# A change to a kernel

A Trainium2 kernel in raw Bass. Each change is traced through the code before it is run; then its result is given, and at the end why.

## The inputs

From the reference program:

~~~python
kernel_name = 'mk_adj_resnorm_d4_adj_r2_2fde83'
~~~

The reference program's inputs, by name, type and shape:

~~~text
x: float32 [16, 512, 128]
adj: float32 [512, 512]
L0_gnn_weight: float32 [128, 128]
L0_gnn_bias: float32 [128]
L1_gnn_w3_w: float32 [128, 256]
L1_gnn_w3_b: float32 [128]
L1_gnn_u3_w: float32 [128, 128]
L1_gnn_u3_b: float32 [128]
L1_gnn_w4_w: float32 [128, 256]
L1_gnn_w4_b: float32 [128]
L1_gnn_w5_w: float32 [128, 256]
L1_gnn_w5_b: float32 [128]
L1_gnn_u5_w: float32 [128, 128]
L1_gnn_u5_b: float32 [128]
L2_gnn_W: float32 [128, 128]
L2_gnn_b: float32 [128]
L3_gnn_W: float32 [2, 128, 128]
L3_gnn_e: float32 [1, 128]
L3_gnn_bias: float32 [128]
~~~

## The kernel

This version passes the check below. Parts that the changes do not touch are left out, as marked.

~~~python
from contextlib import ExitStack
import concourse.bass as bass
from concourse import mybir
P = 128
B, N, D = 16, 512, 128
T = N // P
STEPS = 5
EPS_NORM, EPS_LN = 1e-12, 1e-5
NEG = -9000000000000000.0
LOWEST = -3.0e38
COUNT_CAP = 200.0
F32 = mybir.dt.float32
F32R = mybir.dt.float32r
BF16 = mybir.dt.bfloat16
I32 = mybir.dt.int32
ALU = mybir.AluOpType
ACT = mybir.ActivationFunctionType
L0, L2, L3 = 0, STEPS + 1, STEPS + 2
UNITS = B * (STEPS + 3)
LAST = B * STEPS
BLOCK = 32
BLOCKS = P // BLOCK
AFTER = B * (STEPS + 1)
SWAPPED = [*range(B, LAST), *range(AFTER, AFTER + B)]
LAGS = {"turn": (0, 0, 0, 0), "add": (2, 1, None, None), "stats": (2, 1, 1, 1), "norm": (4, 3, 2, 2), "split": (5, 4, 12, None),
        "cross": (5, None, 10, None), "back": (6, None, 13, None)}
RING = 8
LAST_PROMPT = 10
IN_STEP = 10
SLOTS = UNITS + 1 + LAGS["norm"][3] + 1
def stage(u):
    return u // B
def is_step(u):
    return B <= u < AFTER
def is_inner(u):
    return B <= u < LAST
def turn_lag(u):
    if stage(u) == L0:
        return 2
    if not is_step(u):
        return 1
    k = u - LAST
    return 4 + k // 4 if k <= IN_STEP else k - 5
def lag(what, u):
    if what == "add" and B - 2 <= u < B:
        return 1
    if stage(u) == L0 and what in ("stats", "norm", "split", "cross", "back"):
        return LAGS[what][0] + max(0, u - LAST_PROMPT)
    return LAGS[what][0 if stage(u) == L0 else 1 if is_step(u) else stage(u) - L2 + 2]
NORMED = sorted((u for u in range(UNITS) if not is_inner(u)), key=lambda u: (u + turn_lag(u), -u))
ADDED = [*range(B - 3), B - 2, B - 3, B - 1]
SPLIT = sorted((u for u in NORMED if stage(u) != L3), key=lambda u: u + turn_lag(u) + lag("split", u))
def norms_at(s, what):
    return [u for u in NORMED if lag(what, u) is not None and u + turn_lag(u) + lag(what, u) == s]
def by_dve(n):
    return T // 2 if n <= LAST_PROMPT or is_step(n) and n - LAST >= IN_STEP - 2 else 0
SHARED = [u for u in NORMED if by_dve(u)]
HALVES = (slice(0, T // 2), slice(T // 2, T))
ADJ_AT = 9
BEFORE_AT = 2
OWNER_AT = 4
WEIGHTS_AT = 13
CHOSEN_AT = [B + 10 + 3 * k for k in range(T)]
LATE_AT = [at + 2 for at in CHOSEN_AT]
VALUE_AT = [at + 2 for at in CHOSEN_AT]
SUM_AT = VALUE_AT[-1] + 4
WHOLE_AT = SUM_AT + T + 1
L2_AT = WHOLE_AT + T + 3
assert L2_AT + T <= 4 * B
DIAG_AT = LAST
DIAG_EXP_AT = AFTER + 3
EXP_AT = AFTER + 5
INV_AT = EXP_AT + T
MIX_AT = EXP_AT + T + 1
assert MIX_AT + T <= UNITS - B
DOWN_AT = 1 + LAGS["cross"][2]
OUT_AT = 1 + LAGS["norm"][3]
def turns_at(s):
    found = []
    if s == ADJ_AT:
        found.append(("adj", 0))
    if MIX_AT <= s < MIX_AT + T:
        found.append(("mix", s - MIX_AT))
    found += [("back", u) for u in norms_at(s, "cross") if stage(u) == L0]
    if s == BEFORE_AT:
        found.append(("before", 0))
    if s == OWNER_AT:
        found.append(("owner", 0))
    if WEIGHTS_AT <= s < WEIGHTS_AT + 2:
        found.append(("weights", s - WEIGHTS_AT))
    if s in CHOSEN_AT:
        found.append(("chosen", CHOSEN_AT.index(s)))
    if s in VALUE_AT:
        found.append(("value", VALUE_AT.index(s)))
    found += [("result", u) for u in norms_at(s, "turn") if is_step(u)]
    return found
TURNS = [x for s in range(SLOTS) for x in turns_at(s)]
TURN_NO = {x: i for i, x in enumerate(TURNS)}
SWAP_LAG = 6
Z_BEHIND = 0
def swaps(u):
    return sum(v <= u and v % 2 == u % 2 for v in SWAPPED)
def swap_lag(u):
    return 3 if is_step(u) else DOWN_AT
def read_by_act(turn):
    return turn[0] == "back"
def reads(k):
    return sum(read_by_act(x) == read_by_act(TURNS[k]) for x in TURNS[:k + 1])
def nth(order, u):
    return order.index(u) + 1
def flat(v):
    return v.rearrange("p a n -> p (a n)")
def graph_layers(nc, x, adj, w0, b0, w3, b3, u3, ub3, w4, b4, w5, b5, u5, ub5, w2, b2, wl3, e, bl3, mix_dram, d_dram, swap_dram, out):
    with ExitStack() as ctx:
        def sb(name, shape, dt=F32):
            return ctx.enter_context(nc.sbuf_tensor(name, shape, dt))
        def sem(name):
            return ctx.enter_context(nc.semaphore(name))
        def bank(name):
            return ctx.enter_context(nc.psum_tensor(name, [P, N], F32))
        res = sb("res", [P, B, T, D])
        nat_hi = sb("nat_hi", [P, B, T, D], F32R)
        nat_lo = sb("nat_lo", [P, B, T, D], F32R)
        feat = sb("feat", [P, B, N])
        adj_hi = sb("adj_hi", [P, T, N], F32R)
        adj_lo = sb("adj_lo", [P, T, N], F32R)
        with nc.sbuf_tensor("mix", [P, T, N], F32) as mix:
            pass
        eye_hi = sb("eye_hi", [P, T, N], F32R)
        with nc.sbuf_tensor("chosen", [P, T, N], F32R) as chosen:
            pass
        with ExitStack() as again:
            _, d_cols = (again.enter_context(nc.sbuf_tensor(n, [P, w], F32)) for n, w in (("above_d_cols", (T - 1) * N), ("d_cols", N)))
        eye_lo = sb("eye_lo", [P, T, N], F32R)
        later = sb("later", [P, T, N])
        with nc.sbuf_tensor("rows", [P, T, N], F32) as rows:
            pass
        with nc.sbuf_tensor("share_rows", [P, 2, N], F32) as share_rows:
            pass
        feat_hi, feat_lo, reset_hi, reset_lo = (sb(n, [P, N], F32R) for n in ("feat_hi", "feat_lo", "reset_hi", "reset_lo"))
        agg_hi = sb("agg_hi", [P, 2, N], F32R)
        with nc.sbuf_tensor("agg_all", [P, 2, N], F32) as agg_all:
            pass
        agg_lo = sb("agg_lo", [P, 2, N], F32R)
        gate_r = sb("gate_r", [P, 2, N])
        gate_z = sb("gate_z", [P, 2, N])
        cand = sb("cand", [P, 2, N])
        W_R, W_ZR, W_H, U_GATE, U_CAND = range(5)
        w_hi = sb("w_hi", [P, 5, D], F32R)
        w_lo = sb("w_lo", [P, 5, D], F32R)
        W_L0, W_L2, W_L3, W_SELF = range(4)
        with ExitStack() as again:
            _, owner_hi, owner_lo = (again.enter_context(nc.sbuf_tensor(n, [P, w * P], t))
# ... lines 154 to 159 left out
        ident = sb("ident", [P, P])
        ones = sb("ones", [P, P])
        B_R, B_Z, B_H = range(3)
# ... lines 163 to 174 left out
        SHARE_DIAG, SHARE_REST = range(2)
        shares = sb("shares", [P, 2, T])
        before, upto = (gate_r[:, 1, i:i + 1] for i in range(2))
# ... lines 178 to 194 left out
        turn_ps = [bank(f"turn_ps{i}") for i in range(2)]
# ... lines 196 to 218 left out
        x_hi_made, x_lo_made = sem("x_hi_made"), sem("x_lo_made")
        agg_done, agg_hi_made, agg_lo_made = sem("agg_done"), sem("agg_hi_made"), sem("agg_lo_made")
        gate_done = sem("gate_done")
        z_done, cand_done = sem("z_done"), sem("cand_done")
        feat_hi_made, feat_lo_made = sem("feat_hi_made"), sem("feat_lo_made")
        r_made = sem("r_made")
        reset_made, reset_hi_made, reset_lo_made = sem("reset_made"), sem("reset_hi_made"), sem("reset_lo_made")
        z_made, cand_made = sem("z_made"), sem("cand_made")
        diff_made, move_made, state_made = sem("diff_made"), sem("move_made"), sem("state_made")
        turned = sem("turned")
        weighed = sem("weighed")
        swapped, swap_hi_made, swap_lo_made = sem("swapped"), sem("swap_hi_made"), sem("swap_lo_made")
        swap_out, swap_in = ([sem(f"{n}{i}") for i in range(2)] for n in ("swap_out", "swap_in"))
        turn_read, turn_read_act, rows_read = sem("turn_read"), sem("turn_read_act"), sem("rows_read")
        squared, length_made, shift_made = sem("squared"), sem("length_made"), sem("shift_made")
        seeded, bias_seeded, bits_set = sem("seeded"), sem("bias_seeded"), sem("bits_set")
        half_done, eps_added, last_normed = sem("half_done"), sem("eps_added"), sem("last_normed")
        mean_negated = sem("mean_negated")
        statted, aggregated = sem("statted"), sem("aggregated")
        rstd_made = sem("rstd_made")
        normed, normed_act = sem("normed"), sem("normed_act")
        split_hi_made, split_lo_made = sem("split_hi_made"), sem("split_lo_made")
        l2_hi_made, mix_hi_made = sem("l2_hi_made"), sem("mix_hi_made")
        def sums(n):
            return res[:, n % B, :, :] if n < AFTER else layer_ps[n % 4][:, :].rearrange("p (t d) -> p t d", t=T)
        def last_sums():
            one, two = layer_ps[(UNITS - 1) % 4], agg_ps[UNITS % 2]
            return [ps[:, :].rearrange("p (t d) -> p t d", t=T)[:, part, :] for ps, part in zip((one, two), HALVES)]
        def wait_normed(eng, u):
            if by_dve(u):
                eng.wait_ge(normed, nth(SHARED, u))
            if by_dve(u) < T:
                eng.wait_ge(normed_act, nth(NORMED, u))
        block = ctx.enter_context(nc.Block())
        @block.sync
        def _(sp):
            def col(v):
                return v.rearrange("(d o) -> d o", o=1)
            def row(v):
                return v.rearrange("(o d) -> o d", o=1)
            def load_x(b):
                sp.dma_start(res[:, b, :, :], x[b].rearrange("(p t) d -> p t d", t=T)).then_inc(x_in[b], 16)
            for t in range(T):
                if t == T // 2:
# ... lines 263 to 279 left out
            sp.dma_start(e_last[:, :], e[0:1, P - 1:P].to_broadcast([P, 1])).then_inc(param_in, 16)
            for b in range(5, B):
                load_x(b)
            sp.wait_ge(eye_lo_made, T)
            sp.dma_start(adj_hi[:, :, :].bitcast(F32), eye_hi[:, :, :].bitcast(F32)).then_inc(adj_copied, 16)
            sp.dma_start(adj_lo[:, :, :].bitcast(F32), eye_lo[:, :, :].bitcast(F32)).then_inc(adj_copied, 16)
            cells = mix_dram.rearrange("n m -> (n m)")[0:N * N:N + 1].rearrange("(p t) -> p t", t=T)
            def swap(u):
                sp.wait_ge(swapped, nth(SWAPPED, u))
                sp.dma_start(swap_dram[u % B], cand[:, u % 2, :]).then_inc(swap_out[u % 2], 16)
            def swap_back(u):
                sp.wait_ge(swap_out[u % 2], 16 * swaps(u))
                if swaps(u) > 1:
                    sp.wait_ge(swap_in[u % 2], 16 * BLOCKS * (swaps(u) - 1))
                if u >= AFTER:
                    sp.wait_ge(turn_read, reads(TURN_NO["result", u - B]))
                blocks = swap_dram[u % B].rearrange("(a i) (k q d) -> a q i k d", a=BLOCKS, q=BLOCKS, k=T)
                for j in range(BLOCKS):
                    part = slice(j * BLOCK, (j + 1) * BLOCK)
                    if u < AFTER:
                        to = nat_lo[part, u % B, :, :].rearrange("i k (a d) -> i k a d", a=BLOCKS).bitcast(F32)
                        sp.dma_start(to, blocks[:, j].rearrange("a i k d -> i k a d")).then_inc(swap_in[u % 2], 16)
                    else:
                        to = feat[part, u % B, :].rearrange("d (k q i) -> d k q i", k=T, q=BLOCKS)
                        rows_of = swap_dram[u % B].rearrange("(q d) (k a i) -> a d k q i", q=BLOCKS, k=T, a=BLOCKS)
                        sp.dma_start(to, rows_of[j]).then_inc(swap_in[u % 2], 16)
            def slot(s):
                for u in SWAPPED:
                    if u + swap_lag(u) == s:
                        swap(u)
                for u in SWAPPED:
                    if u + swap_lag(u) + 1 == s:
                        swap_back(u)
                if s - 1 in VALUE_AT:
                    k = VALUE_AT.index(s - 1)
                    sp.wait_ge(max_made, k + 1)
                    sp.dma_start(mix_dram.rearrange("(p t) m -> p t m", t=T)[:, k, :], mix[:, k, :]).then_inc(mix_stored, 16)
                k = s - LATE_AT[-1] - 1
                if 0 <= k < T:
                    sp.wait_ge(late_added, T)
                    if k:
                        sp.wait_ge(rows_again, 16 * k)
                    sp.dma_start(later[:, k, :], adj.rearrange("(p t) m -> t p m", t=T)[k]).then_inc(rows_again, 16)
                if s == LATE_AT[-1] + 1:
                    sp.dma_start(w_all[:, W_SELF, :], wl3[0]).then_inc(last_in, 16)
                    sp.dma_start(w_all[:, W_L3, :], wl3[1]).then_inc(last_in, 16)
                if s == SUM_AT + 2:
                    sp.wait_ge(const_made, consts)
                    sp.wait_ge(mix_stored, 16 * T)
                    sp.dma_start(diag[:, :], cells, allow_slow_non_contiguous=True).then_inc(diag_in, 16)
                if s == WHOLE_AT + 3:
                    sp.wait_ge(d_stored, 16)
                    sp.wait_ge(turned, TURN_NO["value", T - 1] + 1)
                    sp.dma_start(d_cols[:, :], d_dram[0:1, :].to_broadcast([P, N])).then_inc(d_cols_in, 16)
                if s == L2_AT:
                    sp.wait_ge(diag_in, 16)
                    sp.dma_start(cells, lowest[:, :], allow_slow_non_contiguous=True).then_inc(diag_cut, 16)
                k = s - L2_AT - T
                if 0 <= k < T:
                    sp.wait_ge(diag_cut, 16)
                    sp.wait_ge(l2_lo_made, T)
                    sp.dma_start(later[:, k, :], mix_dram.rearrange("(p t) m -> t p m", t=T)[k]).then_inc(mix_loaded, 16)
                if s == INV_AT + 1:
                    sp.wait_ge(mix_loaded, 16 * T)
                    sp.wait_ge(shares_made, 2)
                    sp.dma_start(mix_dram[0:2].rearrange("a (t p) -> p a t", p=P), shares[:, :, :],
                                 allow_slow_non_contiguous=True).then_inc(shares_stored, 16)
                if s == INV_AT + 3:
                    sp.wait_ge(shares_stored, 16)
                    sp.wait_ge(gate_done, AFTER)
                    sp.wait_ge(cand_done, AFTER - B)
                    sp.dma_start(share_rows[:, :, :], mix_dram[0:2, :].rearrange("(o a) n -> o a n", o=1)
                                 .to_broadcast([P, 2, N])).then_inc(share_rows_in, 16)
                u = s - OUT_AT
                if UNITS - B <= u < UNITS - 1:
                    wait_normed(sp, u)
                    sp.dma_start(out[u % B].rearrange("(p t) d -> p t d", t=T), res[:, u % B, :, :]).then_inc(stored, 16)
            for s in range(SLOTS):
                slot(s)
            sp.wait_ge(last_normed, 1)
            sp.dma_start(out[B - 1].rearrange("(p t) d -> p t d", t=T), res[:, B - 1, :, :]).then_inc(stored, 16)
            sp.wait_ge(stored, 16 * B)
        PARAMS = 15 * 16
        @block.scalar
        def _(act):
            act.wait_ge(const_made, consts)
            act.activation(exp_sum[:, 0:1], neg[:, :], ACT.Sigmoid)
            for t in range(T):
                if t == 1:
                    act.wait_ge(x_in[0], 16)
                    act.activation(nat_hi[:, 0, :, :], res[:, 0, :, :], ACT.Copy).then_inc(x_hi_made, 1)
                act.wait_ge(eye_turned, t + 1)
                act.activation(eye_hi[:, :, t * P:(t + 1) * P], prep_ps[t][:, :].rearrange("p (k i) -> p k i", k=T),
                               ACT.Copy).then_inc(eye_hi_made, 1)
            for b in range(1, 3):
                act.wait_ge(x_in[b], 16)
                act.activation(nat_hi[:, b, :, :], res[:, b, :, :], ACT.Copy).then_inc(x_hi_made, 1)
            def norm(n, first, end):
                i = NORMED.index(n)
                act.wait_ge(rstd_made, i + 1)
                act.wait_ge(shift_made, i + 1)
                summed = sums(n)
                for t in range(first, end):
                    last = act.activation(res[:, n % B, t, :], summed[:, t, :], ACT.Identity,
                                          scale=rstd[:, i % RING, t:t + 1], bias=shift[:, i % RING, t:t + 1])
                if end == T:
                    last.then_inc(normed_act, 1)
            def slot(s):
                u = s - 2
                if is_step(u):
                    act.wait_ge(z_done, u - B + 1)
                    if u >= B + 2:
                        act.wait_ge(move_made, u - B - 1)
                    act.activation(gate_z[:, u % 2, :], gate_ps[u % 2][:, :], ACT.Sigmoid,
                                   bias=bias[:, B_Z:B_Z + 1]).then_inc(z_made, 1)
                for n in norms_at(s, "split"):
                    if stage(n) != L3:
                        wait_normed(act, n)
                        act.activation(nat_hi[:, n % B, :, :], res[:, n % B, :, :], ACT.Copy).then_inc(split_hi_made, 1)
                for n in norms_at(s, "back"):
                    if stage(n) == L0:
                        k = TURN_NO["back", n]
                        act.wait_ge(turned, k + 1)
                        act.activation(feat[:, n, :], turn_ps[k % 2][:, :], ACT.Copy).then_inc(turn_read_act, 1)
                for n in norms_at(s, "norm"):
                    if stage(n) == L0:
                        norm(n, by_dve(n), T)
                if s < UNITS - B:
                    act.wait_ge(agg_done, s + 1)
                    if s >= 2:
                        act.wait_ge(gate_done, s - 1)
                    act.activation((agg_hi if is_step(s) else agg_all)[:, s % 2, :], agg_ps[s % 2][:, :],
                                   ACT.Copy).then_inc(agg_hi_made, 1)
                k = s - MIX_AT
                if 0 <= k < T:
                    n = TURN_NO["mix", k]
                    act.wait_ge(turned, n + 1)
                    act.wait_ge(agg_done, AFTER)
                    act.activation(adj_hi[:, k, :], turn_ps[n % 2][:, :], ACT.Copy).then_inc(mix_hi_made, 1)
                if s == DIAG_EXP_AT:
                    act.wait_ge(diag_less_max, 1)
# ... lines 421 to 433 left out
                    if is_step(u - 2):
                        act.wait_ge(reset_lo_made, u - 2 - B + 1)
                    act.activation(gate_r[:, u % 2, :], gate_ps[u % 2][:, :], ACT.Sigmoid,
                                   bias=bias[:, B_R:B_R + 1]).then_inc(r_made, 1)
                if is_step(s):
                    if s == B:
                        act.wait_ge(turned, TURN_NO["adj", 0] + 1)
                    if s > B:
                        act.wait_ge(gate_done, s)
                    act.wait_ge(turn_read_act, min(s - B + 1, B) if s < 2 * B else B)
                    if s >= 2 * B:
                        act.wait_ge(state_made, s - 2 * B + 1)
                    act.activation(feat_hi[:, :], feat[:, s % B, :], ACT.Copy).then_inc(feat_hi_made, 1)
                for n in norms_at(s, "norm"):
                    if by_dve(n) == 0 and B <= n < UNITS - 1:
                        norm(n, 0, T // 2)
                u = s - 1
                if is_step(u):
                    act.wait_ge(reset_made, u - B + 1)
                    if u > B:
                        act.wait_ge(cand_done, u - B)
                    act.activation(reset_hi[:, :], gate_r[:, u % 2, :], ACT.Copy).then_inc(reset_hi_made, 1)
                u = s - SWAP_LAG
                if is_inner(u):
                    act.wait_ge(swap_in[u % 2], 16 * BLOCKS * swaps(u))
                    act.activation(flat(nat_hi[:, u % B, :, :]), flat(nat_lo[:, u % B, :, :]).bitcast(F32),
                                   ACT.Copy).then_inc(swap_hi_made, 1)
                for n in norms_at(s, "norm"):
                    if stage(n) != L0 and n < UNITS - 1:
# ... lines 463 to 469 left out
                if s < B:
# ... lines 471 to 473 left out
                    if s >= 4:
                        act.wait_ge(rows_read, nth(ADDED, s - 4))
                    act.activation(layer_ps[s % 4][:, :].rearrange("p (t d) -> p t d", t=T),
                                   bias_rows[:, C_L0:C_L0 + 1, :].to_broadcast([P, T, D]), ACT.Copy).then_inc(bias_seeded, 1)
                if s + 3 < B:
                    act.wait_ge(x_in[s + 3], 16)
                    act.activation(nat_hi[:, s + 3, :, :], res[:, s + 3, :, :], ACT.Copy).then_inc(x_hi_made, 1)
                if s == ADJ_AT:
                    n = TURN_NO["adj", 0]
                    act.wait_ge(turned, n + 1)
                    act.wait_ge(adj_copied, 32)
                    for k in range(T):
# ... lines 486 to 526 left out
        def _(pool):
            steps = [0]
            def link(ins):
                steps[0] += 1
                ins.then_inc(chain_pool, 1)
                pool.wait_ge(chain_pool, steps[0])
# ... lines 533 to 543 left out
            pool.iota(kcol_int[:, :], [[1, 1]], base=1, channel_multiplier=1).then_inc(const_made, 1)
            pool.wait_ge(const_made, consts)
            def slot(s):
                u = s - SWAP_LAG - 1
                if is_inner(u):
                    pool.wait_ge(swap_hi_made, u - B + 1)
                    pool.wait_ge(agg_hi_made, s + 1)
                    pool.tensor_tensor(flat(nat_lo[:, u % B, :, :]), flat(nat_lo[:, u % B, :, :]).bitcast(F32),
                                       flat(nat_hi[:, u % B, :, :]).bitcast(F32), ALU.subtract).then_inc(swap_lo_made, 1)
                for n in norms_at(s, "back"):
                    if stage(n) == L2:
                        pool.wait_ge(share_rows_in, 16)
                        pool.wait_ge(swap_in[n % 2], 16 * BLOCKS * swaps(n))
                        if s < UNITS:
                            pool.wait_ge(agg_done, s + 1)
                        pool.tensor_tensor(feat[:, n % B, :], feat[:, n % B, :], share_rows[:, SHARE_DIAG, :],
                                           ALU.mult).then_inc(weighed, 1)
                if s == 2:
                    pool.wait_ge(param_in, PARAMS)
                    for i, at in enumerate((RAW_W4, RAW_W3, RAW_W5)):
                        link(pool.tensor_tensor(folded[:, i, :], raw[:, at:at + D], raw[:, at + D:at + 2 * D], ALU.add))
                    for i, a, b in ((B_R, 1, 3), (B_Z, 0, 3), (B_H, 2, 4)):
                        pool.tensor_tensor(bias[:, i:i + 1], bias_raw[:, a:a + 1], bias_raw[:, b:b + 1], ALU.add)
                    pool.tensor_tensor(folded[:, 1, :], folded[:, 1, :], folded[:, 0, :], ALU.subtract).then_inc(folded_made, 1)
                for n in norms_at(s, "turn"):
                    if stage(n) == L0:
                        r = length[:, n % 4, :]
                        pool.wait_ge(squared, T * (n + 1))
                        link(pool.tensor_scalar(r, r, EPS_NORM ** 2, None, ALU.max))
                        pool.tensor_tensor(r, r, half[:, :], ALU.pow).then_inc(length_made, 1)
                for n in norms_at(s, "stats"):
                    i = NORMED.index(n)
                    if n >= UNITS - 2:
                        pool.wait_ge(eps_added, n - UNITS + 3)
                        pool.tensor_tensor(rstd[:, i % RING, :], mean_var[:, i % RING, :, 1], half[:, :],
                                           ALU.pow).then_inc(rstd_made, 1)
                        if n == UNITS - 2:
                            pool.wait_ge(mean_negated, 1)
                            pool.wait_ge(rstd_made, i + 1)
                            pool.tensor_tensor(shift[:, i % RING, :], shift[:, i % RING, :], rstd[:, i % RING, :],
                                               ALU.mult).then_inc(shift_made, 1)
                        continue
                    pool.wait_ge(aggregated, i + 1)
                    r = mean_var[:, i % RING, :, 1]
                    back = shift[:, i % RING, :]
                    link(pool.tensor_scalar(back, mean_var[:, i % RING, :, 0], -1.0, None, ALU.mult))
                    link(pool.tensor_scalar(r, r, EPS_LN, None, ALU.add))
                    pool.tensor_tensor(rstd[:, i % RING, :], r, half[:, :], ALU.pow).then_inc(rstd_made, 1)
                    pool.wait_ge(rstd_made, i + 1)
                    pool.tensor_tensor(back, back, rstd[:, i % RING, :], ALU.mult).then_inc(shift_made, 1)
                if s == SUM_AT + T:
                    pool.wait_ge(row_sum_made, T)
                    link(pool.tensor_scalar(row_sum[:, :], row_sum[:, :], 1.0, None, ALU.add))
                    pool.tensor_tensor(row_d[:, :], row_sum[:, :], half[:, :], ALU.pow).then_inc(row_d_made, 1)
                if s == DIAG_AT:
                    pool.wait_ge(max_made, T)
                    pool.wait_ge(diag_in, 16)
                    pool.tensor_tensor(diag[:, :], diag[:, :], row_max[:, :], ALU.add).then_inc(diag_less_max, 1)
# ... lines 602 to 604 left out
        def _(dve):
            steps = [0]
            def link(ins):
                steps[0] += 1
                ins.then_inc(chain_dve, 1)
                dve.wait_ge(chain_dve, steps[0])
            def last_norm(i):
# ... lines 612 to 630 left out
                dve.tensor_tensor(res[:, B - 1, :, :], res[:, B - 1, :, :],
                                  rstd[:, i % RING, :, None].to_broadcast([P, T, D]), ALU.mult).then_inc(last_normed, 1)
            def x_lo(b):
                dve.wait_ge(x_hi_made, b + 1)
                dve.tensor_tensor(nat_lo[:, b, :, :], res[:, b, :, :], nat_hi[:, b, :, :].bitcast(F32),
                                  ALU.subtract).then_inc(x_lo_made, 1)
            dve.memset(zeros[:, :].bitcast(F32), 0.0).then_inc(zeros_made, 1)
            def mask_rows(t):
                dve.wait_ge(adj_in[t], 16)
                dve.tensor_scalar(mask[:, t * N:(t + 1) * N], rows[:, t, :], 0.0, None, ALU.is_gt).then_inc(mask_made, 1)
            for t in range(T):
# ... lines 642 to 647 left out
                dve.tensor_tensor(eye_lo[:, :, cols], prep_ps[t][:, :].rearrange("p (k i) -> p k i", k=T),
                                  eye_hi[:, :, cols].bitcast(F32), ALU.subtract).then_inc(eye_lo_made, 1)
            x_lo(1)
            x_lo(2)
            mask_rows(2)
            mask_rows(3)
            def slot(s):
                def turn_of(*key):
                    dve.wait_ge(turned, TURN_NO[key] + 1)
                    return turn_ps[TURN_NO[key] % 2]
                for n in norms_at(s, "cross"):
                    if stage(n) == L2:
                        wait_normed(dve, n)
                        if n - 2 >= AFTER:
                            dve.wait_ge(swap_out[n % 2], 16 * swaps(n - 2))
                        dve.transpose(cand[:, n % 2, :], flat(res[:, n % B, :, :])).then_inc(swapped, 1)
                if s == BEFORE_AT + 1:
                    link(dve.tensor_copy(kk, kk_int))
                    link(dve.tensor_copy(kcol[:, :], kcol_int[:, :]))
                    dve.tensor_copy(before[:, :], turn_of("before", 0)[:, 0:1]).then_inc(turn_read, 1)
                    dve.wait_ge(turn_read, reads(TURN_NO["before", 0]))
                    link(dve.tensor_tensor(upto[:, :], before[:, :], count[:, T * N - 1:T * N], ALU.add))
                    link(dve.tensor_scalar(owner, kk, before[:, 0:1], None, ALU.is_gt))
# ... lines 671 to 676 left out
                if s == OWNER_AT + 1:
# ... lines 678 to 680 left out
                    dve.scalar_tensor_tensor(out=owner_lo[:, :], in0=ps, scalar=e_col[:, 0:1],
                                             in1=owner_hi[:, :].bitcast(F32), op0=ALU.mult,
                                             op1=ALU.subtract).then_inc(turn_read, 1)
                k = s - WEIGHTS_AT - 1
                if 0 <= k < 2:
# ... lines 686 to 689 left out
                    dve.tensor_tensor(w_lo[:, w, :], ps[:, 0:cols].rearrange("p (a d) -> p a d", d=D),
                                      w_hi[:, w, :].bitcast(F32), ALU.subtract).then_inc(turn_read, 1)
                if s - 1 in CHOSEN_AT:
                    k = CHOSEN_AT.index(s - 1)
                    dve.tensor_scalar(chosen[:, k, :], turn_of("chosen", k)[:, :], kcol[:, 0:1], None,
                                      ALU.is_equal).then_inc(turn_read, 1)
                if s - 1 in VALUE_AT:
                    k = VALUE_AT.index(s - 1)
                    dve.wait_ge(late_added, k + 1)
                    dve.tensor_tensor_reduce(out=mix[:, k, :], in0=mix[:, k, :], in1=turn_of("value", k)[:, :],
                                             scale=1.0, scalar=LOWEST, op0=ALU.add, op1=ALU.max,
                                             accum_out=row_max[:, k:k + 1]).then_inc(turn_read, 1)
                    dve.wait_ge(turn_read, reads(TURN_NO["value", k]))
                    dve.tensor_scalar(row_max[:, k:k + 1], row_max[:, k:k + 1], -1.0, None, ALU.mult).then_inc(max_made, 1)
# ... lines 704 to 768 left out
                if is_step(s):
                    dve.wait_ge(feat_hi_made, s - B + 1)
                    dve.tensor_tensor(feat_lo[:, :], feat[:, s % B, :], feat_hi[:, :].bitcast(F32),
                                      ALU.subtract).then_inc(feat_lo_made, 1)
                u = s - 1
                if is_step(u):
                    dve.wait_ge(reset_hi_made, u - B + 1)
                    dve.tensor_tensor(reset_lo[:, :], gate_r[:, u % 2, :], reset_hi[:, :].bitcast(F32),
                                      ALU.subtract).then_inc(reset_lo_made, 1)
                u = s - 2
                if is_step(u):
# ... lines 780 to 782 left out
                for n in norms_at(s, "stats"):
# ... lines 784 to 787 left out
                    if is_step(n):
                        dve.wait_ge(turn_read, reads(TURN_NO["result", n]))
                    elif n < B:
                        dve.wait_ge(rows_read, nth(ADDED, n))
                    else:
                        dve.wait_ge(gate_done, n + 1)
# ... lines 794 to 797 left out
                    for t in range(T):
                        last = dve.bn_aggr(mean_var[:, i % RING, t, :], stats[:, i % 4, t, :])
                    last.then_inc(aggregated, 1)
                    if n == UNITS - 2:
                        mean, var = (mean_var[:, i % RING, :, j] for j in range(2))
                        dve.wait_ge(aggregated, i + 1)
                        dve.tensor_scalar(var, var, EPS_LN, None, ALU.add).then_inc(eps_added, 1)
                        dve.tensor_scalar(shift[:, i % RING, :], mean, -1.0, None, ALU.mult).then_inc(mean_negated, 1)
                for n in norms_at(s, "split"):
                    if stage(n) != L3:
                        dve.wait_ge(split_hi_made, nth(SPLIT, n))
                        dve.tensor_tensor(nat_lo[:, n % B, :, :], res[:, n % B, :, :],
                                          nat_hi[:, n % B, :, :].bitcast(F32), ALU.subtract).then_inc(split_lo_made, 1)
                k = s - MIX_AT
                if 0 <= k < T:
                    dve.wait_ge(mix_hi_made, k + 1)
                    dve.tensor_tensor(adj_lo[:, k, :], turn_ps[TURN_NO["mix", k] % 2][:, :],
                                      adj_hi[:, k, :].bitcast(F32), ALU.subtract).then_inc(turn_read, 1)
                if s + 3 < B:
                    x_lo(s + 3)
                if s == ADJ_AT:
                    dve.wait_ge(adj_hi_made, 1)
                    for k in range(T):
                        own = slice(k * P, (k + 1) * P)
                        last = dve.tensor_tensor(adj_lo[:, k, own], turn_ps[TURN_NO["adj", 0] % 2][:, own],
                                                 adj_hi[:, k, own].bitcast(F32), ALU.subtract)
                    last.then_inc(turn_read, 1)
                if s == 0:
                    dve.wait_ge(const_made, consts)
                    dve.wait_ge(mask_made, T)
                    dve.tensor_tensor_scan(count, mask, cap[:, 0:1].to_broadcast([P, T * N]), 0.0, ALU.add,
                                           ALU.min).then_inc(counted, 1)
                if s in LATE_AT:
                    k = LATE_AT.index(s)
# ... lines 832 to 838 left out
                if 0 <= k < T:
# ... lines 840 to 843 left out
                    dve.wait_ge(l2_whole, 2 * k + 1)
                    dve.tensor_tensor(later[:, k, own], later[:, k, own], ident[:, :], ALU.add).then_inc(l2_whole, 1)
                k = s - L2_AT
                if 0 <= k < T:
                    dve.wait_ge(l2_hi_made, k + 1)
                    dve.scalar_tensor_tensor(out=eye_lo[:, k, :], in0=later[:, k, :],
                                             scalar=row_d[:, k:k + 1], in1=eye_hi[:, k, :].bitcast(F32), op0=ALU.mult,
                                             op1=ALU.subtract).then_inc(l2_lo_made, 1)
                k = s - L2_AT + 1
                if 0 <= k < T:
# ... lines 854 to 875 left out
        def _(pe):
# ... lines 877 to 882 left out
            def turn_rows(to, m, k):
                for t in range(T):
                    last = pe.transpose(to[:, t * P:(t + 1) * P], m[:, t, k:k + T * (P - 1) + 1:T], ident[:, :])
                return last
            def turn_chunk(t):
                pe.wait_ge(adj_in[t], 16)
                for k in range(T):
                    block = prep_ps[t][:, k * P:(k + 1) * P]
                    last = pe.transpose(block, rows[:, t, k:k + T * (P - 1) + 1:T], ident[:, :])
                    if k == t:
                        last = pe.matmul(block, ident[:, :], ident[:, :], start=False, stop=True,
                                         skip_group_check=True)
                last.then_inc(eye_turned, 1)
            def first_sums(half, part):
                cols = slice(half * (N // 2), (half + 1) * (N // 2))
                x, m = (nat_lo if part == 1 else nat_hi), (eye_lo if part == 2 else eye_hi)
                for k in range(T):
                    last = pe.matmul(agg_ps[0][:, cols], x[:, 0, k, :], m[:, k, cols], start=part == 0 and k == 0,
                                     stop=part == 2 and k == T - 1)
                return last
# ... lines 903 to 918 left out
            def product(ps, w, hi, lo, start, stop, lo_made=None, count=0):
                pe.matmul(ps, w_hi[:, w, :], hi, start=start, stop=False, skip_group_check=True)
                pe.matmul(ps, w_lo[:, w, :], hi, start=False, stop=False, skip_group_check=True)
                if lo_made is not None:
                    pe.wait_ge(lo_made, count)
                return pe.matmul(ps, w_hi[:, w, :], lo, start=False, stop=stop, skip_group_check=True)
            def by_rows(ps, m, w, stop):
                for t in range(T):
                    last = pe.matmul(ps[:, t * P:(t + 1) * P], m[:, t * P:(t + 1) * P], w_all[:, w, :], start=False,
                                     stop=stop, skip_group_check=True)
                return last
# ... lines 930 to 961 left out
            def candidate(u):
                if u >= B + 2:
                    pe.wait_ge(cand_made, u - 2 - B + 1)
                else:
                    pe.wait_ge(rows_read, nth(ADDED, u - 2))
                product(cand_ps[u % 2][:, :], W_H, agg_hi[:, u % 2, :], agg_lo[:, u % 2, :], True, False)
            def update_gate(u):
                pe.wait_ge(r_made, u - B + 1)
                product(gate_ps[u % 2][:, :], W_ZR, agg_hi[:, u % 2, :], agg_lo[:, u % 2, :], False,
                        True).then_inc(z_done, 1)
            def slot(s):
                if 0 < s < UNITS:
                    if s < B:
                        pe.wait_ge(x_lo_made, s + 1)
                    elif 2 * B <= s < AFTER:
                        pe.wait_ge(swap_lo_made, s - 2 * B + 1)
                    else:
                        pe.wait_ge(split_lo_made, nth(SPLIT, s - B))
                    if is_step(s - 2):
                        pe.wait_ge(agg_lo_made, s - 2 - B + 1)
                    elif s >= 2:
                        pe.wait_ge(agg_hi_made, s - 1)
                    if s == B:
                        pe.wait_ge(turn_read, reads(TURN_NO["adj", 0]))
                    if s == AFTER:
                        pe.wait_ge(l2_lo_made, T)
                    m_hi, m_lo = (adj_hi, adj_lo) if is_step(s) or stage(s) == L3 else (eye_hi, eye_lo)
                    b, ps = s % B, agg_ps[s % 2][:, :]
                    for k in range(T):
                        if s == AFTER + B:
                            pe.wait_ge(turn_read, reads(TURN_NO["mix", k]))
                        pe.matmul(ps, nat_hi[:, b, k, :], m_hi[:, k, :], start=(k == 0), stop=False)
                        pe.matmul(ps, nat_hi[:, b, k, :], m_lo[:, k, :], start=False, stop=False)
                        last = pe.matmul(ps, nat_lo[:, b, k, :], m_hi[:, k, :], start=False, stop=(k == T - 1))
                        if k == Z_BEHIND and is_step(s - 2):
                            update_gate(s - 2)
                    last.then_inc(agg_done, 1)
                u = s - 2
                if is_step(u):
# ... lines 1001 to 1006 left out
                if is_step(u):
                    if is_step(u - 2):
                        pe.wait_ge(z_made, u - 2 - B + 1)
                    else:
                        pe.wait_ge(rows_read, nth(ADDED, u - 4))
                    if u == B:
                        pe.wait_ge(turn_read, reads(TURN_NO["weights", 1]))
                    pe.wait_ge(feat_hi_made, u - B + 1)
                    product(gate, U_GATE, feat_hi[:, :], feat_lo[:, :], True, False, feat_lo_made, u - B + 1)
                    pe.wait_ge(agg_hi_made, u + 1)
                    product(gate, W_R, *parts, False, True, agg_lo_made, u - B + 1).then_inc(gate_done, 1)
                    if u >= B + 2:
                        candidate(u)
                elif 0 <= u < UNITS:
                    layer(u)
                for kind, i in turns_at(s):
                    k = TURN_NO[kind, i]
                    to = turn_ps[k % 2]
                    if k >= 2:
                        if read_by_act(TURNS[k - 2]):
                            pe.wait_ge(turn_read_act, reads(k - 2))
                        if k - 1 > sum(map(read_by_act, TURNS[:k - 1])):
                            pe.wait_ge(turn_read, sum(not read_by_act(x) for x in TURNS[:k - 1]))
                    if kind == "result":
                        pe.wait_ge(state_made, i - B + 1)
                        for t in range(T):
                            last = pe.transpose(to[:, t * P:(t + 1) * P], feat[:, i % B, t * P:(t + 1) * P], ident[:, :])
                    elif kind == "back":
                        wait_normed(pe, i)
                        for t in range(T):
                            last = pe.transpose(to[:, t * P:(t + 1) * P], res[:, i % B, t, :], ident[:, :])
                    elif kind == "adj":
                        for k in range(T):
                            last = pe.transpose(to[:, k * P:(k + 1) * P], rows[:, k, k:k + T * (P - 1) + 1:T], ident[:, :])
                    elif kind == "mix":
                        pe.wait_ge(exp_made, T)
                        last = turn_rows(to, later, i)
                    elif kind == "before":
                        pe.wait_ge(counted, 1)
                        last = pe.matmul(to[:, 0:1], tri, count[:, T * N - 1:T * N], start=True, stop=True)
# ... lines 1047 to 1060 left out
                    elif kind == "value":
                        pe.wait_ge(turn_read, reads(TURN_NO["chosen", i]))
                        pe.matmul(to[:, :], owner_hi[:, :], chosen[:, i, :], start=True, stop=False)
                        last = pe.matmul(to[:, :], owner_lo[:, :], chosen[:, i, :], start=False, stop=True)
                    last.then_inc(turned, 1)
                u = s - 1
                if B <= u < B + 2:
# ... lines 1068 to 1070 left out
_INS = ['x', 'adj', 'L0_gnn_weight', 'L0_gnn_bias', 'L1_gnn_w3_w', 'L1_gnn_w3_b', 'L1_gnn_u3_w', 'L1_gnn_u3_b',
        'L1_gnn_w4_w', 'L1_gnn_w4_b', 'L1_gnn_w5_w', 'L1_gnn_w5_b', 'L1_gnn_u5_w', 'L1_gnn_u5_b', 'L2_gnn_W',
        'L2_gnn_b', 'L3_gnn_W', 'L3_gnn_e', 'L3_gnn_bias']
def kernel(**inputs):
# ... lines 1075 to 1079 left out
    for name in _INS:
        a = np.ascontiguousarray(inputs[name])
        arrays[f"in_{name}"] = a
        args.append(nc.dram_tensor(f"in_{name}", a.shape, mybir.dt.from_np(a.dtype), kind="ExternalInput").ap())
    args.append(nc.dram_tensor("mix_rows", (N, N), F32, kind="Internal").ap())
    args.append(nc.dram_tensor("d_cols_row", (1, N), F32, kind="Internal").ap())
    args.append(nc.dram_tensor("state_blocks", (B, P, N), F32, kind="Internal").ap())
    args.append(nc.dram_tensor("out", (B, N, D), F32, kind="ExternalOutput").ap())
# ... lines 1088 to 1091 left out
~~~

## The check

Each version is built for the chip and then run in the instruction-level simulator with its race detector on. The run must end, and the outputs must be finite and agree with the reference within bounds. A version can fail by a data race, a semaphore race, a deadlock, NaN or inf, wrong values, a read of memory that it has not written, or a refusal by the build. The simulator fills memory that was never written with NaN and refuses most reads of bytes that still belong to an earlier tile.

## Change 1, to the kernel above

~~~diff
--- before.py
+++ after.py
@@ -81,7 +81,6 @@
         found.append(("adj", 0))
     if MIX_AT <= s < MIX_AT + T:
         found.append(("mix", s - MIX_AT))
-    found += [("back", u) for u in norms_at(s, "cross") if stage(u) == L0]
     if s == BEFORE_AT:
         found.append(("before", 0))
     if s == OWNER_AT:
@@ -102,10 +101,9 @@
     return sum(v <= u and v % 2 == u % 2 for v in SWAPPED)
 def swap_lag(u):
     return 3 if is_step(u) else DOWN_AT
-def read_by_act(turn):
-    return turn[0] == "back"
 def reads(k):
-    return sum(read_by_act(x) == read_by_act(TURNS[k]) for x in TURNS[:k + 1])
+    return k + 1
+STAGED_HIGH = 8
 def nth(order, u):
     return order.index(u) + 1
 def flat(v):
@@ -131,6 +129,8 @@
             pass
         with ExitStack() as again:
             _, d_cols = (again.enter_context(nc.sbuf_tensor(n, [P, w], F32)) for n, w in (("above_d_cols", (T - 1) * N), ("d_cols", N)))
+        with nc.sbuf_tensor("late_staged", [P, 2, N], F32) as late_staged:
+            pass
         eye_lo = sb("eye_lo", [P, T, N], F32R)
         later = sb("later", [P, T, N])
         with nc.sbuf_tensor("rows", [P, T, N], F32) as rows:
@@ -140,6 +140,8 @@
         feat_hi, feat_lo, reset_hi, reset_lo = (sb(n, [P, N], F32R) for n in ("feat_hi", "feat_lo", "reset_hi", "reset_lo"))
         agg_hi = sb("agg_hi", [P, 2, N], F32R)
         with nc.sbuf_tensor("agg_all", [P, 2, N], F32) as agg_all:
+            pass
+        with nc.sbuf_tensor("early_staged", [P, 2, N], F32) as early_staged:
             pass
         agg_lo = sb("agg_lo", [P, 2, N], F32R)
         gate_r = sb("gate_r", [P, 2, N])
@@ -229,7 +231,9 @@
         weighed = sem("weighed")
         swapped, swap_hi_made, swap_lo_made = sem("swapped"), sem("swap_hi_made"), sem("swap_lo_made")
         swap_out, swap_in = ([sem(f"{n}{i}") for i in range(2)] for n in ("swap_out", "swap_in"))
-        turn_read, turn_read_act, rows_read = sem("turn_read"), sem("turn_read_act"), sem("rows_read")
+        turn_read, rows_read = sem("turn_read"), sem("rows_read")
+        back_swapped, x_low_made, back_low_made = sem("back_swapped"), sem("x_low_made"), sem("back_low_made")
+        back_out, back_in = ([sem(f"{n}{i}") for i in range(2)] for n in ("back_out", "back_in"))
         squared, length_made, shift_made = sem("squared"), sem("length_made"), sem("shift_made")
         seeded, bias_seeded, bits_set = sem("seeded"), sem("bias_seeded"), sem("bits_set")
         half_done, eps_added, last_normed = sem("half_done"), sem("eps_added"), sem("last_normed")
@@ -239,6 +243,8 @@
         normed, normed_act = sem("normed"), sem("normed_act")
         split_hi_made, split_lo_made = sem("split_hi_made"), sem("split_lo_made")
         l2_hi_made, mix_hi_made = sem("l2_hi_made"), sem("mix_hi_made")
+        def staged(n):
+            return (early_staged if n <= STAGED_HIGH else late_staged)[:, n % 2, :]
         def sums(n):
             return res[:, n % B, :, :] if n < AFTER else layer_ps[n % 4][:, :].rearrange("p (t d) -> p t d", t=T)
         def last_sums():
@@ -286,6 +292,8 @@
             cells = mix_dram.rearrange("n m -> (n m)")[0:N * N:N + 1].rearrange("(p t) -> p t", t=T)
             def swap(u):
                 sp.wait_ge(swapped, nth(SWAPPED, u))
+                if u < 2 * B:
+                    sp.wait_ge(back_in[u % 2], 16 * BLOCKS * ((u - B) // 2 + 1))
                 sp.dma_start(swap_dram[u % B], cand[:, u % 2, :]).then_inc(swap_out[u % 2], 16)
             def swap_back(u):
                 sp.wait_ge(swap_out[u % 2], 16 * swaps(u))
@@ -303,7 +311,24 @@
                         to = feat[part, u % B, :].rearrange("d (k q i) -> d k q i", k=T, q=BLOCKS)
                         rows_of = swap_dram[u % B].rearrange("(q d) (k a i) -> a d k q i", q=BLOCKS, k=T, a=BLOCKS)
                         sp.dma_start(to, rows_of[j]).then_inc(swap_in[u % 2], 16)
+            def back(n):
+                sp.wait_ge(back_swapped, n + 1)
+                sp.dma_start(swap_dram[n], staged(n)).then_inc(back_out[n % 2], 16)
+            def back_to_rows(n):
+                sp.wait_ge(back_out[n % 2], 16 * (n // 2 + 1))
+                if n >= 2:
+                    sp.wait_ge(back_in[n % 2], 16 * BLOCKS * (n // 2))
+                rows_of = swap_dram[n].rearrange("(q d) (k a i) -> a d k q i", q=BLOCKS, k=T, a=BLOCKS)
+                for j in range(BLOCKS):
+                    to = feat[j * BLOCK:(j + 1) * BLOCK, n, :].rearrange("d (k q i) -> d k q i", k=T, q=BLOCKS)
+                    sp.dma_start(to, rows_of[j]).then_inc(back_in[n % 2], 16)
             def slot(s):
+                for n in norms_at(s, "cross"):
+                    if stage(n) == L0:
+                        back(n)
+                for n in norms_at(s - 1, "cross"):
+                    if stage(n) == L0:
+                        back_to_rows(n)
                 for u in SWAPPED:
                     if u + swap_lag(u) == s:
                         swap(u)
@@ -396,11 +421,6 @@
                     if stage(n) != L3:
                         wait_normed(act, n)
                         act.activation(nat_hi[:, n % B, :, :], res[:, n % B, :, :], ACT.Copy).then_inc(split_hi_made, 1)
-                for n in norms_at(s, "back"):
-                    if stage(n) == L0:
-                        k = TURN_NO["back", n]
-                        act.wait_ge(turned, k + 1)
-                        act.activation(feat[:, n, :], turn_ps[k % 2][:, :], ACT.Copy).then_inc(turn_read_act, 1)
                 for n in norms_at(s, "norm"):
                     if stage(n) == L0:
                         norm(n, by_dve(n), T)
@@ -440,7 +460,8 @@
                         act.wait_ge(turned, TURN_NO["adj", 0] + 1)
                     if s > B:
                         act.wait_ge(gate_done, s)
-                    act.wait_ge(turn_read_act, min(s - B + 1, B) if s < 2 * B else B)
+                    if s < 2 * B:
+                        act.wait_ge(back_in[s % 2], 16 * BLOCKS * ((s - B) // 2 + 1))
                     if s >= 2 * B:
                         act.wait_ge(state_made, s - 2 * B + 1)
                     act.activation(feat_hi[:, :], feat[:, s % B, :], ACT.Copy).then_inc(feat_hi_made, 1)
@@ -550,6 +571,15 @@
                     pool.wait_ge(agg_hi_made, s + 1)
                     pool.tensor_tensor(flat(nat_lo[:, u % B, :, :]), flat(nat_lo[:, u % B, :, :]).bitcast(F32),
                                        flat(nat_hi[:, u % B, :, :]).bitcast(F32), ALU.subtract).then_inc(swap_lo_made, 1)
+                if s + 2 < B and s:
+                    pool.wait_ge(x_hi_made, s + 3)
+                    pool.tensor_tensor(flat(nat_lo[:, s + 2, :, :]), flat(res[:, s + 2, :, :]),
+                                       flat(nat_hi[:, s + 2, :, :]).bitcast(F32), ALU.subtract).then_inc(x_low_made, 1)
+                for n in norms_at(s - 1, "split"):
+                    if stage(n) == L0:
+                        pool.wait_ge(split_hi_made, nth(SPLIT, n))
+                        pool.tensor_tensor(flat(nat_lo[:, n, :, :]), flat(res[:, n, :, :]),
+                                           flat(nat_hi[:, n, :, :]).bitcast(F32), ALU.subtract).then_inc(back_low_made, 1)
                 for n in norms_at(s, "back"):
                     if stage(n) == L2:
                         pool.wait_ge(share_rows_in, 16)
@@ -656,6 +686,13 @@
                     dve.wait_ge(turned, TURN_NO[key] + 1)
                     return turn_ps[TURN_NO[key] % 2]
                 for n in norms_at(s, "cross"):
+                    if stage(n) == L0:
+                        wait_normed(dve, n)
+                        if n >= 2:
+                            dve.wait_ge(back_out[n % 2], 16 * (n // 2))
+                        if n == STAGED_HIGH + 1:
+                            dve.wait_ge(agg_done, B)
+                        dve.transpose(staged(n), flat(res[:, n, :, :])).then_inc(back_swapped, 1)
                     if stage(n) == L2:
                         wait_normed(dve, n)
                         if n - 2 >= AFTER:
@@ -804,7 +841,7 @@
                         dve.tensor_scalar(var, var, EPS_LN, None, ALU.add).then_inc(eps_added, 1)
                         dve.tensor_scalar(shift[:, i % RING, :], mean, -1.0, None, ALU.mult).then_inc(mean_negated, 1)
                 for n in norms_at(s, "split"):
-                    if stage(n) != L3:
+                    if is_step(n):
                         dve.wait_ge(split_hi_made, nth(SPLIT, n))
                         dve.tensor_tensor(nat_lo[:, n % B, :, :], res[:, n % B, :, :],
                                           nat_hi[:, n % B, :, :].bitcast(F32), ALU.subtract).then_inc(split_lo_made, 1)
@@ -813,8 +850,6 @@
                     dve.wait_ge(mix_hi_made, k + 1)
                     dve.tensor_tensor(adj_lo[:, k, :], turn_ps[TURN_NO["mix", k] % 2][:, :],
                                       adj_hi[:, k, :].bitcast(F32), ALU.subtract).then_inc(turn_read, 1)
-                if s + 3 < B:
-                    x_lo(s + 3)
                 if s == ADJ_AT:
                     dve.wait_ge(adj_hi_made, 1)
                     for k in range(T):
@@ -971,12 +1006,16 @@
                         True).then_inc(z_done, 1)
             def slot(s):
                 if 0 < s < UNITS:
-                    if s < B:
+                    if s < 3:
                         pe.wait_ge(x_lo_made, s + 1)
+                    elif s < B:
+                        pe.wait_ge(x_low_made, s - 2)
+                    elif s < 2 * B:
+                        pe.wait_ge(back_low_made, s - B + 1)
                     elif 2 * B <= s < AFTER:
                         pe.wait_ge(swap_lo_made, s - 2 * B + 1)
                     else:
-                        pe.wait_ge(split_lo_made, nth(SPLIT, s - B))
+                        pe.wait_ge(split_lo_made, nth(SPLIT, s - B) - B)
                     if is_step(s - 2):
                         pe.wait_ge(agg_lo_made, s - 2 - B + 1)
                     elif s >= 2:
@@ -1023,18 +1062,11 @@
                     k = TURN_NO[kind, i]
                     to = turn_ps[k % 2]
                     if k >= 2:
-                        if read_by_act(TURNS[k - 2]):
-                            pe.wait_ge(turn_read_act, reads(k - 2))
-                        if k - 1 > sum(map(read_by_act, TURNS[:k - 1])):
-                            pe.wait_ge(turn_read, sum(not read_by_act(x) for x in TURNS[:k - 1]))
+                        pe.wait_ge(turn_read, reads(k - 2))
                     if kind == "result":
                         pe.wait_ge(state_made, i - B + 1)
                         for t in range(T):
                             last = pe.transpose(to[:, t * P:(t + 1) * P], feat[:, i % B, t * P:(t + 1) * P], ident[:, :])
-                    elif kind == "back":
-                        wait_normed(pe, i)
-                        for t in range(T):
-                            last = pe.transpose(to[:, t * P:(t + 1) * P], res[:, i % B, t, :], ident[:, :])
                     elif kind == "adj":
                         for k in range(T):
                             last = pe.transpose(to[:, k * P:(k + 1) * P], rows[:, k, k:k + T * (P - 1) + 1:T], ident[:, :])
~~~

### Trace

1. Hunks in order:
- `turns_at` loses the "back" turns; `reads(k)` becomes `k + 1`; `STAGED_HIGH = 8` is added.
- `late_staged` [P,2,N] is allocated and released before `eye_lo`; `early_staged` [P,2,N] is allocated and released after `agg_all`, before `agg_lo`.
- `turn_read_act` goes; `back_swapped`, `x_low_made`, `back_low_made`, `back_out[2]`, `back_in[2]` arrive, with `staged(n)`.
- SP: `swap` gains a `back_in` wait; `back` and `back_to_rows` route L0 rows through `swap_dram` into `feat`.
- ACT: the copy from `turn_ps` to `feat` goes; `feat_hi` waits on `back_in`.
- Pool: it takes `nat_lo` for x (b=3..15) and for the L0 split.
- DVE: L0 transposes into `staged(n)`; its split narrows to `is_step(n)`; `x_lo(s + 3)` goes.
- PE: waits on the low parts change, and "back" transposes go.

2. Turn semaphores. The last reader of each turn in printed code increments `turn_read`, one per turn. For turn k in bank k%2, PE waits `reads(k - 2)` = k-1, the reads of turns 0..k-2. Turn 2 waits 1, turn 3 waits 2. The removed ACT reader and its semaphore leave together. Closed.

3. x low parts. Pool runs for s=1..13, giving b=s+2=3..15, with `x_hi_made >= s+3` = b+1. ACT produces b=3 in slot 0 and b=15 in slot 12. PE at s=3 waits `x_low_made >= 1`, at s=15 waits 13, and there are 13 increments. b=0..2 keep `x_lo_made`. DVE norms that overwrite `res[b]` depend on the sums, which come after PE consumed the aggregate. Closed.

4. L0 split on Pool. `norms_at(s - 1, "split")`: n=0 splits in slot 7 on ACT, Pool slot 8; n=10 in 17 and 18; n=15 in slot 15+2+10=27, Pool 28. PE at s=16 waits 1, at s=31 waits 16. The order of L0 units is ascending, so the counts match. Closed.

5. DMA route. `back(n)` waits `back_swapped >= n+1`. `back_to_rows(n)` waits `back_out[n%2] >= 16*(n//2+1)` and, for n>=2, `back_in >= 64*(n//2)`. For n=0: 16, no second wait; n=8: 80 and 256; n=15: 128 and 448. DVE unit n waits for the DMA of n-2 before rewriting its half, so no two outgoing DMAs share a semaphore in flight. The four return DMAs of one unit do share one, but readers wait for the whole 64, which cannot be filled by n+2 since n+2 is issued only after 64. ACT at s=16 waits 64 and at s=31 waits 512. `swap(16)` waits 64 before overwriting `swap_dram[0]`. Layout: the vector transpose works in 32x32 blocks according to the Trainium skill's VectorE page, and the return pattern is that used for L2 units. Closed.

6. Where is `early_staged`? The idiom `with nc.sbuf_tensor(...): pass` takes the next address and gives it back; `chosen` and `d_cols` lie on `eye_lo` that way. After `agg_hi` comes `agg_all`, released; then `early_staged`, released; then `agg_lo`. All three are 2*512*4 = 4096 bytes per partition at one start. So `early_staged[:, i, :]` is exactly `agg_all[:, i, :]`.

7. Is `agg_all` idle while `early_staged` is used? ACT: `act.activation((agg_hi if is_step(s) else agg_all)[:, s % 2, :], agg_ps[s % 2][:, :], ACT.Copy)`. For s=0..15 the target is `agg_all`. DVE transposes n=0..8 in slots n+7 = 7..15. By hand:
- s=6: ACT writes `agg_all[:, 0]`; unit 6 is taken by PE's `layer(6)` in slot 7.
- s=7: DVE writes `staged(0)`, the same 2048 bytes per partition, waiting only on `wait_normed(dve, 0)`.
- s=8: ACT writes `agg_all[:, 0]` again after `agg_done >= 9` and `gate_done >= 7`, while SP's `back(0)` DMA may still read `staged(0)`.
- s=15: DVE writes `staged(8)` in half 0; ACT wrote unit 14 there in slot 14.

8. Could some chain order these? ACT's wait for slot 8 leads to PE's aggregate 8, which waits `x_low_made >= 6` and `agg_hi_made >= 7`, and to the layer of unit 6. Neither names `back_swapped` or `back_out`. In the other direction, DVE before n=0 waits norms of unit 0 and, for n>=2, `back_out`; none of it names a read of `agg_all` for unit 6. The body of `layer` is left out, but the ACT and DVE writes, and ACT write against DMA read, need no unseen line. The accesses are unordered.

9. `late_staged` lies on `eye_lo` rows 0 and 1. n=9 in slot 16 waits `agg_done >= B`, so the stage 0 reads of `eye_lo` are finished. `chosen` also lies there: `chosen[:, 0, :]` is written in DVE slot 27, over `staged(14)`, filled in slot 25. DVE's n=15 wait is on `back_out[1]`, not `back_out[0]`, and no printed wait before the write covers DMA 14. This is a second possible race, narrower in time.

10. DVE split counts. L2 units have `LAGS["split"][2]` = 12, so they are in SPLIT; `if is_step(n)` now skips them and Pool handles only L0. `split_lo_made` reaches 16, from units 80..95. PE waits `nth(SPLIT, s - B) - B`. Unit 94 splits in slot 107; units 95 and 96 both in slot 109 (95+10+4 and 96+1+12). The tie follows NORMED, where 96 (97) precedes 95 (105). So nth is 32 for 96 and 33 for 95. PE at s=111 waits 33-16 = 17, above the 16 that the printed lines supply. That is a hang, late in the run.

11. Weighing. The hang of step 10 belongs to PE slot 111. The overlap of step 7 begins in slot 7 and repeats over nine units; it is unordered on every schedule, and the race detector meets it about a hundred slots earlier. Wrong values would follow from it as well. The forecast is a data race on the bytes shared by `agg_all` and `early_staged`, with the deadlock as the second candidate.

Verdict before the run: it fails with a data race (chance of passing: 2 in 100).

### Result

The version failed with a data race.

~~~text
RaceCondition: Single-core race (core 0)
WRITE(early_staged) without proper synchronization with prior op READ(agg_all) which is PE instruction #131, but this WRITE is only synchronized with PE instructions through #130.
Prior Instruction I-7053 :  PE Matmult wait:S[agg_hi_made]>=5 out=[dt.float32@gate_ps0_set:[[512, 128], [1, 128]]] in=[dt.float32@w_all_set:[[512, 128], [1, 128]], dt.float32@agg_all_set:[[1024, 128], [1, 128]]] start_tensor_calc=False stop_tensor_calc=True tile_size=(128, 128) tile_position=(0, 0) 
Current Instruction I-4388 : DVE StreamTranspose wait:S[normed_act]>=1 out=[dt.float32@early_staged_set:[[1024, 128], [1, 512]]] in=[dt.float32@res_set:[[8192, 128], [1, 512]]]  update:S[back_swapped]++1
~~~

## Trying a fix

Steps 6 to 8 found this fault: the DVE `StreamTranspose` writes `early_staged` while PE #131 reads `agg_all`, on the same bytes. The tensor fits over `agg_hi`, idle until slot 16, where ACT must wait for `back_out`. Steps 9 and 10 name two further faults, mended too: `chosen` over `late_staged`, and the missing L2 splits.

~~~diff
--- before.py
+++ after.py
@@ -139,8 +139,8 @@
             pass
         feat_hi, feat_lo, reset_hi, reset_lo = (sb(n, [P, N], F32R) for n in ("feat_hi", "feat_lo", "reset_hi", "reset_lo"))
+        with nc.sbuf_tensor("early_staged", [P, 2, N], F32) as early_staged:
+            pass
         agg_hi = sb("agg_hi", [P, 2, N], F32R)
         with nc.sbuf_tensor("agg_all", [P, 2, N], F32) as agg_all:
-            pass
-        with nc.sbuf_tensor("early_staged", [P, 2, N], F32) as early_staged:
             pass
         agg_lo = sb("agg_lo", [P, 2, N], F32R)
@@ -427,4 +427,6 @@
                 if s < UNITS - B:
                     act.wait_ge(agg_done, s + 1)
+                    if B <= s < B + 2:
+                        act.wait_ge(back_out[s % 2], 16 * ((STAGED_HIGH + 2 - s % 2) // 2))
                     if s >= 2:
                         act.wait_ge(gate_done, s - 1)
@@ -729,4 +731,6 @@
                 if s - 1 in CHOSEN_AT:
                     k = CHOSEN_AT.index(s - 1)
+                    if k < 2:
+                        dve.wait_ge(back_out[k], 16 * (B // 2))
                     dve.tensor_scalar(chosen[:, k, :], turn_of("chosen", k)[:, :], kcol[:, 0:1], None,
                                       ALU.is_equal).then_inc(turn_read, 1)
@@ -842,5 +846,5 @@
                         dve.tensor_scalar(shift[:, i % RING, :], mean, -1.0, None, ALU.mult).then_inc(mean_negated, 1)
                 for n in norms_at(s, "split"):
-                    if is_step(n):
+                    if stage(n) not in (L0, L3):
                         dve.wait_ge(split_hi_made, nth(SPLIT, n))
                         dve.tensor_tensor(nat_lo[:, n % B, :, :], res[:, n % B, :, :],
~~~

ACT waits for 80 and 64 on `back_out`, the transfers of units 0 to 8, before writing `agg_hi`. DVE waits for 128 before `chosen` rows 0 and 1. These transfers are issued in slots 15, 25 and 27 at the latest, ahead of their waiters, so no cycle appears. The L2 splits again supply `split_lo_made`. The space total is unchanged. The main risk is a left-out line that uses `agg_hi` early or orders something by the removed turns. Chance of passing: 72 in 100.

The patched version passed the check.

The run confirms that the patched version passes; it was not run on a chip. The patch cures the overlap and keeps the DMA route. It adds waits: ACT in slots 16 and 17 and DVE in slots 27 and 30 wait for outgoing transfers. "idle until slot 16" rests partly on left-out lines. No run tested the L2 split line alone. By the count of step 10 the printed lines need the L2 split line. The try calls the overlap of `chosen` a fault, but step 9 shows only a possible race, so the need for those waits is not proven.

## Why change 1 failed

The deciding rule comes from code and message: accesses through two names that share bytes must be ordered wherever at least one of them writes, and between engines that takes a wait or a chain of waits. Here the pair without one is a read through `agg_all` and a later write through `early_staged`.

Before the change ACT alone wrote `agg_all` during stage 0, held back by `act.wait_ge(gate_done, s - 1)`, and the stage 0 rows went to `feat` through `turn_ps`. The only other name on those bytes in the printed code was `agg_lo`, which PE reads for the step units, so no staging buffer shared them during stage 0.

The second rule, for step 10: a count that a reader waits for must be recounted when some of its increments are removed.

A chip would be exposed too (not run): the Trainium skill's architecture overview says engines run in parallel and synchronize only through semaphores. Slot 7 can also destroy unit 6's sums before the layer in that slot reads them.

The trace in hindsight. The forecast was right. Steps 6 to 8 decided it: same address, same half, no ordering wait. Their example pairs were ACT's write and the DMA read around units 6 and 8; the message reports PE's read for unit 4, on the same bytes. Step 8 set aside the left-out `layer`; the message supplied that read.

Step 10's hang recounts correctly: unit 95 is 33rd in `SPLIT`, so PE at s = 111 waits for 17 while only 16 increments exist. The failing run stopped before it. In the patched version the L2 units increment again.

Step 9's doubt about `chosen[:, 0, :]` over `staged(14)` was never reported by a run. The printed lines of the failing version do not show what orders that pair, and a left-out wait may do so. The patched version orders it openly with a wait for 128 on `back_out[0]`, and `chosen[:, 1, :]` over `staged(15)` with the same count on `back_out[1]`.

To carry over. When a new buffer is laid over released space, list every other name whose bytes overlap it, whatever its start address. Check for each half that a wait or a chain of waits orders the old name's last accesses before the new writer, and the new name's last accesses, DMA reads included, before the next owner's write.
